# Group-normalised eight-head self-attention with output projection and residual over a batch

A Trainium2 kernel in raw Bass, and a series of changes to it. Each change is traced through the code, then its result is given.

The code implies C = 512 and T = 2304, so each batch has 4 head pairs, 24 blocks of 384 queries, 18 key tiles, and 54 two-step slots per pair. In `stream`, tensor computes scores, scalar exponentiates them into an eight-slot `probs` ring, gpsimd adds up denominators, and tensor multiplies by the values into `oacc`. There the q, k and v products, the group statistics and the denominator broadcasts (`finish`) share one bank, `pool_bank`: `batch_plan` places them in slots, `stream_uses` numbers them by completion, and `bank_for` makes each use wait until the one before it is freed. Vector normalises each block and sync sends it to `att` in DRAM; `projection` reads `att` back and adds the residual. The engines are ordered only by counting semaphores, and the statistics and normalised input of the next batch are made during the current one.

## The inputs

The reference program's inputs, by name, type and shape:

~~~text
x: float32 [4, 512, 48, 48]
L0_conv_gn_w: float32 [512]
L0_conv_gn_b: float32 [512]
L0_conv_qkv_w: float32 [1536, 512]
L0_conv_qkv_b: float32 [1536]
L0_conv_proj_w: float32 [512, 512]
L0_conv_proj_b: float32 [512]
~~~

## The kernel

This version passes the check below. Parts that the changes do not touch are left out, as marked.

~~~python
import concourse.bass as bass
from concourse import mybir
from contextlib import ExitStack
def attention_block_program(nc, x, gn_w, gn_b, wqkv_t, bqk, bv, wproj_t, bproj, att, out):
    fp32 = mybir.dt.float32
    fp32r = mybir.dt.float32r
    ALU = mybir.AluOpType
    ACT = mybir.ActivationFunctionType
    AX = mybir.AxisListType
    B, C, T = x.shape
    H = 8
    D = C // H
    CT = C // 128
    GROUP = C // 32
    EPS = 1e-5
    SCALE = float(D) ** -0.5
    PAIRS = H // 2
    N = 384
    CH = T // N
    QT = N // 128
    KT = T // 128
    STEPS = KT * CH
    BSTEPS = PAIRS * STEPS
    GS = 2
    SLOTS = STEPS // GS
    BLOCKS = PAIRS * CH
    BLOCK_SLOTS = KT // GS
    ADDS = KT - 1
    VG = KT // 3
    RING = 8
    PRIMED = 1
    PJ = CH * CT
    XPARTS = 3
    XW = T // XPARTS
    XITEMS = CT * XPARTS
    PIECES = 4
    FIN_AFTER = 2
    AHEAD = KT + 6
    UNIT_KEYS = (256, 512)
    EARLY_Q = 2
    PROBS_PRIMED = AHEAD + 1
    INNER, LAST = range(2)
    PARTS = 4
    SPREAD = (((0, 0, 2), (1, 2, 4)), ((3, 0, 1), (4, 1, 2), (5, 2, 4)), ((6, 0, 1), (7, 1, 2), (8, 2, 4)))
    LAST_OWN_Q = (((0, 0, 2), (1, 2, 4)), ((3, 0, 2), (4, 2, 4)), ((5, 0, 2), (6, 2, 4)), ((7, 0, 2), (8, 2, 4)))
    FINAL_OWN_Q = (((0, 0, 2), (1, 2, 4)), ((4, 0, 1), (6, 1, 2), (8, 2, 3), (10, 3, 4)),
                   ((12, 0, 1), (14, 1, 2), (16, 2, 3), (18, 3, 4)), ((21, 0, 1), (23, 1, 2), (25, 2, 3), (27, 3, 4)))
    LAST_RUNS = ((13, (1, 1, 2)), (16, (1, 1, 1, 1)),
                 *((r + d, n) for r in (21, 30, 39) for d, n in ((0, (1, 1, 2)), (3, (1, 1, 2)), (6, (2, 2)))),
                 *((r, (2, 2)) for r in (48, 50, 52)))
    STATS_AT, STATS_EVERY = 30, 2
    MEAN_SLOT, VAR_SLOT, COEF_SLOT = 29, 38, 41
    COEF_PARTS = 8
    NORM_AT, NORM_EVERY = 18, 2
    COEF_SLOTS = [(PAIRS - 2) * SLOTS + COEF_SLOT + n for n in range(COEF_PARTS)]
    SPLIT_AT = 43
    def kind_of(p):
        return LAST if p == PAIRS - 1 else INNER
    def batch_plan(more_batches):
        before, after = ([[] for _ in range(PAIRS * SLOTS)] for _ in range(2))
        def whole(at, s, key):
            at[s].append((key, 0, PARTS))
        for p in range(PAIRS):
            s0, kind = p * SLOTS, kind_of(p)
            own_q = [("q", p, c) for c in range(EARLY_Q, CH)]
            next_k = [("k", p + 1, c) for c in range(CH)]
            next_q = [("q", p + 1, c) for c in range(EARLY_Q)]
            next_v = [("v", p + 1, g) for g in range(VG)]
            if kind == INNER:
                for n, key in enumerate(own_q + next_k + next_q + next_v):
                    for s, a, b in SPREAD[n % 3]:
                        before[s0 + n // 3 * BLOCK_SLOTS + s].append((key, a, b))
            else:
                for key, parts in zip(own_q, LAST_OWN_Q if more_batches else FINAL_OWN_Q):
                    for s, a, b in parts:
                        before[s0 + s].append((key, a, b))
                if more_batches:
                    for key, (s, parts) in zip(next_k + next_q + next_v, LAST_RUNS):
                        done = 0
                        for n in parts:
                            before[s0 + s].append((key, done, done + n))
                            s, done = s + 1, done + n
            if p == PAIRS - 2 and more_batches:
                whole(before, s0 + MEAN_SLOT, ("groupmean", PAIRS, 0))
                whole(before, s0 + VAR_SLOT, ("groupvar", PAIRS, 0))
            for j in range(CH):
                if (p, j) != (PAIRS - 1, CH - 1):
                    whole(after, s0 + BLOCK_SLOTS * (j + 1) + FIN_AFTER, ("finish", p, j))
        return before, after
    def completed(items):
        return [key for key, _, b in items if b == PARTS]
    PLANS = [batch_plan(True), batch_plan(False)]
    TAIL = ("finish", PAIRS - 1, CH - 1)
    def stream_uses(plan):
        before, after = plan
        keys = [k for i in range(PAIRS * SLOTS) for k in completed(before[i] + after[i])] + [TAIL]
        return {k: n for n, k in enumerate(keys)}
    USES = [stream_uses(plan) for plan in PLANS]
    def prep_numbers(keys):
        return {k: n for n, k in enumerate(k for k in keys if k[0] in "qk")}
    PREPS = [prep_numbers(uses) for uses in USES]
    FIRST_BANKS = 5
# ... lines 103 to 113 left out
    FIRST = first_order()
    FIRST_USES = {k: (n % FIRST_BANKS, n // FIRST_BANKS)
                  for n, k in enumerate(k for k in FIRST if k[0] != "aux")}
    FIRST_PREPS = prep_numbers(FIRST_USES)
    FIRST_UNITS = [k for k in FIRST if k[0] == "aux"]
    def first_count(bank):
        return sum(1 for k, _ in FIRST_USES.values() if k == bank)
    def use(b, last, key):
        return 0, first_count(0) + len(USES[0]) * b + USES[last][key]
    def prep_number(b, last, key):
        return len(FIRST_PREPS) + len(PREPS[0]) * b + PREPS[last][key]
# ... lines 125 to 129 left out
    neg_rows = nc.dram_tensor("neg_rows", (2 * QT, 128), fp32, kind="Internal").ap()
    def ends_block(unit):
        _, qt, kc = unit
        return kc == CH - 1 and qt % QT == QT - 1
    def block_of(unit):
        p, qt, _ = unit
        return p * CH + qt // QT
    with ExitStack() as ctx:
        def sb(name, shape, dt=fp32):
            return ctx.enter_context(nc.sbuf_tensor(name, shape, dt))
        def sem(name):
            return ctx.enter_context(nc.semaphore(name))
# ... lines 142 to 176 left out
        def cols(n):
            return small[:, CT * n:CT * (n + 1)]
# ... lines 179 to 181 left out
        def chunk(c):
            return slice(c * N, (c + 1) * N)
        def unit_keys(kc):
            start = kc // 2 * sum(UNIT_KEYS) + kc % 2 * UNIT_KEYS[0]
            return slice(start, start + UNIT_KEYS[kc % 2])
        def head(e):
            return slice(e * D, (e + 1) * D)
        def pair_bias(bias, p):
            return bias[:, p % PAIRS * 2:p % PAIRS * 2 + 1]
        def prob(s):
            return probs[:, s % RING * 2 * N:(s % RING + 1) * 2 * N]
        proj_sb = probs[:, 0:2 * CT * N].rearrange("p (o n) -> p o n", n=N)
        def xres(i):
            return probs[:, CT * N * (2 + i):CT * N * (3 + i)].rearrange("p (o n) -> p o n", n=N)
        def four(buf):
            return buf[:, 0:CT * N].rearrange("p (k n) -> p k n", n=N)
# ... lines 198 to 202 left out
        scores = ctx.enter_context(nc.psum_tensor("scores", [128, 2, 2, 512], fp32))
        oacc = ctx.enter_context(nc.psum_tensor("oacc", [128, 512], fp32))
        aux_banks = ctx.enter_context(nc.psum_tensor("aux_banks", [128, 2, 512], fp32))
        pool_bank = ctx.enter_context(nc.psum_tensor("pool_bank", [128, 512], fp32))
        def bank(u):
            k = u[0]
            return pool_bank[:, :] if k == 0 else scores[:, (k - 1) // 2, (k - 1) % 2, :]
# ... lines 210 to 257 left out
        block = ctx.enter_context(nc.Block())
        def first_batch(k):
            return k == 0
        def wait_full(engine, u):
            engine.wait_ge(bank_full[u[0]], u[1] + 1)
        def wait_free(engine, u):
            engine.wait_ge(bank_free[u[0]], u[1] + 1)
        def units_done(b, s):
            return AHEAD + BSTEPS * b + s + 1
        def fin_steps(j):
            t = GS * (BLOCK_SLOTS * (j + 1) + FIN_AFTER) + GS
            return [t, t + 1, t + 2, t + 4]
        def pieces_at():
            at = {}
            for p in range(PAIRS):
                for j in range(CH):
                    if (p, j) != (PAIRS - 1, CH - 1):
                        for i, t in enumerate(fin_steps(j)):
                            at.setdefault(p * STEPS + t, []).append((p * CH + j, i))
            return at
        PIECES_AT = pieces_at()
        def put_at():
            return {p * STEPS + fin_steps(j)[-1]: p * CH + j for p in range(PAIRS) for j in range(CH)
                    if (p, j) != (PAIRS - 1, CH - 1)}
        PUT_AT = put_at()
        LAST_S0 = (PAIRS - 1) * STEPS
        STATS_S0 = (PAIRS - 2) * STEPS
        STATS_STEPS = {STATS_S0 + STATS_AT + STATS_EVERY * n: n for n in range(XITEMS)}
        NORM_STEPS = {LAST_S0 + NORM_AT + NORM_EVERY * n: n for n in range(XITEMS)}
        @block.sync
        def _(sp):
            def load_weights(dst, p, col, signal):
                for i in range(2):
                    src = wqkv_t.rearrange("(k c) h n -> c k h n", c=128)[:, :, bass.ds(2 * p + i, 1), col:col + D]
                    sp.dma_start(dst[:, :, head(i)], src.rearrange("c k h n -> c k (h n)")).then_inc(signal, 16)
            def load_x(b, m):
                if m < XITEMS:
                    i, part = m // XPARTS, m % XPARTS
                else:
                    part, i = (m - XITEMS) // CT, (m - XITEMS) % CT
                buf = m % XPARTS
                sp.dma_start(xtile[:, buf, :], x[bass.ds(b, 1), i * 128:(i + 1) * 128, part * XW:(part + 1) * XW]
                             .rearrange("b c t -> (b c) t")).then_inc(x_in[buf], 16)
# ... lines 301 to 311 left out
            def put_block(b, blk):
                p, j = blk // CH, blk % CH
                sp.wait_ge(o_normed, PRIMED + BLOCKS * b + blk + 1)
                sp.dma_start(att[p, :, chunk(j)], o_norm[:, :]).then_inc(att_out, 16)
            def stream(b, last):
                before, _ = PLANS[last]
                nb = b + 1
                for s in range(BSTEPS):
                    p, t = s // STEPS, s % STEPS
                    kind = kind_of(p)
                    if s == STATS_S0 and not last:
                        sp.wait_ge(xn_ready, XITEMS * (b + 1))
                        for m in range(XPARTS):
                            load_x(nb, m)
                    if s in STATS_STEPS and not last:
                        n = STATS_STEPS[s]
                        sp.wait_ge(stats_taken, XITEMS * (b + 1) + n + 1)
                        load_x(nb, n + XPARTS)
                    if s in NORM_STEPS and not last and NORM_STEPS[s] + XPARTS < XITEMS:
                        n = NORM_STEPS[s]
                        sp.wait_ge(xn_ready, XITEMS * (b + 1) + n + 1)
                        load_x(nb, XITEMS + n + XPARTS)
                    unit = unit_at(s, last)
                    if unit is not None and ends_block(unit):
                        blk = block_of(unit)
                        send_max(BLOCKS * b + blk, blk)
                    if s in PUT_AT:
                        blk = PUT_AT[s]
                        put_block(b, blk)
                        if blk == BLOCKS - 4:
                            sp.wait_ge(xn_ready, XITEMS * (b + 1 if last else b + 2))
                            sp.wait_ge(att_out, PRIMED + 16 * (BLOCKS * b + blk + 1))
                            load_att(b, 0)
                            load_att(b, 1)
                        elif blk == BLOCKS - 2:
                            sp.wait_ge(att_out, PRIMED + 16 * (BLOCKS * b + blk + 1))
                            load_next_att(b, 0)
                    if s % GS < GS - 1:
                        continue
                    for key in completed(before[s // GS]):
                        if key == ("q", p, CH - 1) and not (last and p == PAIRS - 1):
                            wait_full(sp, use(b, last, key))
                            load_weights(wq, (p + 1) % PAIRS, 0, wq_in)
                        elif key == ("k", p + 1, CH - 1) and not (last and p >= PAIRS - 2):
                            wait_full(sp, use(b, last, key))
                            load_weights(wk, (p + 2) % PAIRS, D, wk_in)
                        elif key == ("v", p + 1, VG - 1) and not (last and p >= PAIRS - 2):
                            wait_full(sp, use(b, last, key))
                            load_weights(wv, (p + 2) % PAIRS, 2 * D, wv_in)
            def load_att(b, tc):
                i = tc % 2
                sp.dma_start(att_raw[i], att[:, :, chunk(tc)].rearrange("k c t -> c k t")).then_inc(att_back[i], 16)
            def load_next_att(b, tc):
                sp.wait_ge(att_lo_ready, CT * (CH * b + tc + 1))
                load_att(b, tc + 2)
            def chan(ap, b, tc):
                return ap[bass.ds(b, 1), :, chunk(tc)].rearrange("b (k c) t -> c (b k) t", c=128)
            def projection(b):
                sp.wait_ge(pv_done, PRIMED + BSTEPS * (b + 1))
                sp.wait_ge(added, PRIMED + ADDS * BLOCKS * (b + 1))
                for tc in range(2):
                    sp.dma_start(xres(tc), chan(x, b, tc)).then_inc(xres_in[tc], 16)
                for tc in range(CH):
                    i = tc % 2
                    if tc == 2:
                        sp.wait_ge(att_out, PRIMED + 16 * BLOCKS * (b + 1))
                    if tc + 3 < CH:
                        load_next_att(b, tc + 1)
                    if tc == 1:
                        put_block(b, BLOCKS - 1)
                    sp.wait_ge(out_ready, PRIMED + PJ * b + CT * (tc + 1))
                    sp.dma_start(chan(out, b, tc), xres(i)).then_inc(stored[i], 16)
                    if tc + 2 < CH:
                        sp.wait_ge(stored[i], PRIMED + 16 * (CH // 2 * b + tc // 2 + 1))
                        sp.dma_start(xres(i), chan(x, b, tc + 2)).then_inc(xres_in[i], 16)
            for s in (att_out, stored[0], stored[1]):
                sp.sem_inc(s, PRIMED)
            for i in range(CT):
# ... lines 390 to 405 left out
            def batch(b, last):
                stream(b, last)
                projection(b)
            for b in range(B):
                batch(b, b == B - 1)
            for i in range(2):
                sp.wait_ge(stored[i], PRIMED + 16 * (CH // 2) * B)
            sp.wait_ge(att_out, PRIMED + 16 * BLOCKS * B)
            for par in range(2):
                sp.wait_ge(seeds_in[par], 16 * BLOCKS // 2 * B)
            for signal in (wq_in, wk_in, wv_in):
                sp.wait_ge(signal, 32 * PAIRS * B)
        @block.tensor
        def _(pe):
            mm = nc.tensor.matmul
            def bank_for(u):
                if u[1] > 0:
                    pe.wait_ge(bank_free[u[0]], u[1])
                return bank(u)
            def filled(ins, u):
                ins.then_inc(bank_full[u[0]], 1)
            def prep(w, c, u, since=0, until=PARTS):
                to = bank(u) if since else bank_for(u)
                for k in range(CT * since // PARTS, CT * until // PARTS):
# ... lines 430 to 432 left out
                if until == PARTS:
                    filled(last, u)
            def v_group(vg, u, since=0, until=PARTS):
                to = bank(u) if since else bank_for(u)
                for n in range(3 * CT * since // PARTS, 3 * CT * until // PARTS):
# ... lines 438 to 451 left out
            def group_mean(k, u):
                pe.wait_ge(stats_done, CT * (k + 1))
                filled(mm(bank_for(u)[:, 0:CT], groups[:, :], meanvar[:, :, 0], start=True, stop=True), u)
            def group_var(k, u):
                pe.wait_ge(dev_ready, k + 1)
                filled(mm(bank_for(u)[:, 0:CT], groups[:, :], tmp, start=True, stop=True), u)
            def finish(b, blk, u):
                pe.wait_ge(added, PRIMED + ADDS * (BLOCKS * b + blk + 1))
                to = bank_for(u)
                for e in range(2):
                    last = mm(to[head(e), 0:N], ones[:, :], denom[:, blk % 2, e * N:(e + 1) * N],
                              start=True, stop=True)
                filled(last, u)
# ... lines 465 to 481 left out
            def make_pv(s, b, last):
                p, t = s // STEPS, s % STEPS
                kt = t % KT
                if t == 0 and p > 0:
                    wait_free(pe, use(b, last, ("v", p, VG - 1)))
                pe.wait_ge(probs_ready, PROBS_PRIMED + BSTEPS * b + s + 1)
                if kt == 0:
                    pe.wait_ge(o_saved, PRIMED + BLOCKS * b + p * CH + t // KT)
                for e in range(2):
                    ins = mm(oacc[head(e), 0:N], vals[p % 2][:, kt, head(e)],
                             prob(s)[:, e * N:(e + 1) * N], start=(kt == 0), stop=(kt == KT - 1))
                ins.then_inc(pv_done, 1)
            def unit_of_step(s, b, last):
                unit = unit_at(s, last)
                if unit is None:
                    return
                p, qt, kc = unit
                if kc == 0 and qt % QT == 0:
                    if qt == 0:
                        wait_free(pe, use(b, last, ("k", p, CH - 1)))
                    wait_free(pe, use(b, last, ("q", p, qt // QT)))
                max_unit(AHEAD + BSTEPS * b + s, p, qt, kc)
            def behind(key, since, until, b, last):
                kind, p, i = key
                u = use(b, last, key)
                pairs = PAIRS * b + p
                if kind == "q":
                    if since == 0:
                        pe.wait_ge(wq_in, 32 * (pairs + 1))
                    prep(wq, i, u, since, until)
                elif kind == "k":
                    if since == 0:
                        pe.wait_ge(wk_in, 32 * (pairs + 1))
                    if p == PAIRS and i % 2 == 0:
                        pe.wait_ge(xn_ready, XITEMS * (b + 1) + CT * (i // 2 + 1))
                    prep(wk, i, u, since, until)
                elif kind == "v":
                    if since == 0:
                        pe.wait_ge(wv_in, 32 * (pairs + 1))
                    v_group(i, u, since, until)
                elif kind == "finish":
                    finish(b, p * CH + i, u)
                elif kind == "groupmean":
                    group_mean(b + 1, u)
                else:
                    group_var(b + 1, u)
            def stream(b, last):
                before, after = PLANS[last]
                for i in range(PAIRS * SLOTS):
                    first, second = GS * i, GS * i + 1
                    unit_of_step(first, b, last)
                    make_scores(first, b)
                    make_scores(second, b)
                    unit_of_step(second, b, last)
                    for key, since, until in before[i]:
                        behind(key, since, until, b, last)
                    if i:
                        make_pv(first - 2, b, last)
                        make_pv(first - 1, b, last)
                    for key, since, until in after[i]:
                        behind(key, since, until, b, last)
                make_pv(BSTEPS - 2, b, last)
                make_pv(BSTEPS - 1, b, last)
            def projection(b, last):
                pe.wait_ge(wproj_lo_ready, 1)
                for tc in range(CH):
                    i = tc % 2
                    if tc == 2:
                        finish(b, BLOCKS - 1, use(b, last, TAIL))
                        if not last:
                            wait_free(pe, use(b, last, ("v", PAIRS, VG - 1)))
                    for low in range(2):
                        pe.wait_ge(att_lo_ready if low else att_hi_ready, CT * (CH * b + tc + 1))
                        products = ([(wproj_hi, att_lo[i])] if low
                                    else [(wproj_hi, att_hi[i]), (wproj_lo, att_hi[i])])
                        for ot in range(CT):
                            n = tc * CT + ot
                            if not low and n >= 4:
                                pe.wait_ge(proj_saved, PRIMED + PJ * b + n - 3)
                            for w, a in products:
                                for k in range(CT):
                                    ins = mm(scores[:, n // 2 % 2, n % 2, 0:N], w[:, k, ot * 128:(ot + 1) * 128],
                                             a[:, k, :], start=(not low and w is wproj_hi and k == 0),
                                             stop=(low == 1 and k == CT - 1))
                            if low:
                                ins.then_inc(proj_full, 1)
# ... lines 568 to 570 left out
            for key in FIRST:
# ... lines 572 to 586 left out
                elif kind in ("q", "k"):
                    pe.wait_ge(wq_in if kind == "q" else wk_in, 32)
                    pe.wait_ge(xn_ready, CT * (j // 2 + 1))
                    prep(wq if kind == "q" else wk, j, u)
# ... lines 591 to 604 left out
            def batch(b, last):
                stream(b, last)
                projection(b, last)
# ... lines 608 to 610 left out
        def _(act):
            a = nc.scalar.activation
            def high_part(dst, c, bias, u):
                wait_full(act, u)
                a(dst[:, chunk(c)], bank(u)[:, 0:N], ACT.Identity, bias=bias).then_inc(hi_ready, 1)
# ... lines 616 to 619 left out
            def sqrt(u):
                wait_free(act, u)
                a(root, gvar, ACT.Sqrt).then_inc(root_ready, 1)
            def normalize(n, k):
                part, i = n // CT, n % CT
                to = xn[:, i, part * XW:(part + 1) * XW]
                tile = to
                if not first_batch(k):
                    tile = xtile[:, n % XPARTS, :]
                    act.wait_ge(x_in[n % XPARTS], 16 * (2 * CT * (k - 1) + (XITEMS + n) // XPARTS + 1))
                act.wait_ge(coefs_ready, k + 1)
                a(to, tile, ACT.Identity, scale=next_a[:, i:i + 1], bias=next_b[:, i:i + 1]).then_inc(xn_ready, 1)
            def save_o(b, blk):
                act.wait_ge(pv_done, PRIMED + BSTEPS * b + KT * (blk + 1))
                act.wait_ge(o_normed, PRIMED + BLOCKS * b + blk)
                a(o_raw[:, :], oacc[:, 0:N], ACT.Copy).then_inc(o_saved, 1)
            def att_high(b, tc, rows=slice(0, CT)):
# ... lines 637 to 640 left out
            def exponentials(s, b):
                if s == 0:
                    act.wait_ge(out_ready, PRIMED + PJ * b)
                if s == RING // 2:
                    for i in range(2):
                        act.wait_ge(stored[i], PRIMED + 16 * (CH // 2) * b)
                if s >= RING:
                    gone = s - RING
                    act.wait_ge(pv_done, PRIMED + BSTEPS * b + gone + 1)
                    act.wait_ge(added, PRIMED + ADDS * (BLOCKS * b + gone // KT) + max(1, gone % KT))
                act.wait_ge(scores_full, BSTEPS * b + s + 1)
                a(prob(s).rearrange("p (h n) -> p h n", n=N), scores[:, s % 2, :, 0:N], ACT.Exp,
# ... lines 653 to 664 left out
            def behind(key, b, last):
                kind, p, i = key
                u = use(b, last, key)
                if kind == "q":
                    high_part(q_hi, i, pair_bias(bias_q, p), u)
                elif kind == "k":
                    high_part(k_hi[p % 2], i, pair_bias(bias_k, p), u)
                elif kind == "v":
                    v_group(vals[p % 2], i, u)
                elif kind == "groupvar":
                    sqrt(u)
            def stream(b, last):
                before, after = PLANS[last]
                for i in range(PAIRS * SLOTS):
                    for s in range(GS * i, GS * i + GS):
                        exponentials(s, b)
                    for s in range(GS * i + 2, min(GS * i + 4, BSTEPS)):
                        seed(s, b)
                    for key in completed(before[i]):
                        behind(key, b, last)
                    if i and i % BLOCK_SLOTS == 0:
                        save_o(b, i // BLOCK_SLOTS - 1)
                    for key in completed(after[i]):
                        behind(key, b, last)
                    for s in range(GS * i, GS * i + GS):
                        if s in NORM_STEPS and not last:
                            if NORM_STEPS[s] == 0:
                                wait_full(act, use(b, last, ("q", PAIRS - 1, CH - 1)))
                            normalize(NORM_STEPS[s], b + 1)
                    n = i - (PAIRS - 1) * SLOTS - SPLIT_AT
                    if 0 <= n < CT:
                        att_high(b, 0, slice(n, n + 1))
                save_o(b, BLOCKS - 1)
            def projection(b, last):
                att_high(b, 1)
                act.wait_ge(res_coefs_ready, b + 1)
                for n in range(PJ):
                    act.wait_ge(proj_full, PJ * b + n + 1)
                    if n >= 8:
                        act.wait_ge(out_ready, PRIMED + PJ * b + n - 7)
                    else:
                        act.wait_ge(added, PRIMED + ADDS * BLOCKS * (b + 1) - (RING - 1 - n // 2))
                    a(proj_sb[:, n % 8, :], scores[:, n // 2 % 2, n % 2, 0:N], ACT.Identity,
                      bias=res_b[:, n % CT:n % CT + 1]).then_inc(proj_saved, 1)
                    if n % CT == CT - 1 and n // CT + 2 < CH:
                        att_high(b, n // CT + 2)
                    if n == PJ - 3 and not last:
                        seed(0, b + 1, PRIMED + PJ * b + n + 1)
                    if n == PJ - 1 and not last:
                        seed(1, b + 1, PRIMED + PJ * b + n + 1)
# ... lines 715 to 742 left out
        def _(dve):
            v = nc.vector
            NORM_LINKS = 7
            def low_part(hi, lo, c, bias, u, n):
                dve.wait_ge(hi_ready, n + 1)
                v.scalar_tensor_tensor(lo[:, chunk(c)], bank(u)[:, 0:N], bias, hi[:, chunk(c)].bitcast(fp32),
                                       ALU.add, ALU.subtract).then_inc(bank_free[u[0]], 1)
            def unit_max(n, qt, kc, rows_negated):
                dve.wait_ge(aux_full, n + 1)
# ... lines 752 to 766 left out
            def take_stats(n, k):
                i, part = n // XPARTS, n % XPARTS
                if first_batch(k):
                    tile = xn[:, i, part * XW:(part + 1) * XW]
                    if part == 0:
                        dve.wait_ge(x0_in[i], 16)
                else:
                    tile = xtile[:, part, :]
                    dve.wait_ge(x_in[part], 16 * (2 * CT * (k - 1) + i + 1))
                if part == 0 and (i or not first_batch(k)):
                    dve.wait_ge(stats_done, CT * k + i)
                for c in range(2):
                    last = v.bn_stats(stats[:, 2 * part + c, :], tile[:, c * N:(c + 1) * N])
                last.then_inc(stats_taken, 1)
                if part == XPARTS - 1:
                    dve.wait_ge(stats_taken, XPARTS * (CT * k + i + 1))
                    v.memset(spare[:, :], 0.0)
                    v.bn_aggr(meanvar[:, i, :], stats[:, :, :]).then_inc(stats_done, 1)
            def link(ins, n):
                ins.then_inc(chain, 1)
                dve.wait_ge(chain, n)
            def deviations(k, u):
                at = NORM_LINKS * k
                wait_full(dve, u)
                if not first_batch(k):
                    dve.wait_ge(coefs_ready, k)
                v.tensor_tensor(dev, meanvar[:, :, 0], bank(u)[:, 0:CT], ALU.subtract)
                v.tensor_copy(gmean, bank(u)[:, 0:CT]).then_inc(bank_free[u[0]], 1)
                wait_free(dve, u)
                link(v.tensor_tensor(inv, dev, dev, ALU.mult), at + 1)
                v.tensor_tensor(tmp, inv, meanvar[:, :, 1], ALU.add).then_inc(dev_ready, 1)
            def group_variance(u):
                wait_full(dve, u)
                v.tensor_scalar_add(gvar, bank(u)[:, 0:CT], EPS).then_inc(bank_free[u[0]], 1)
            def coefs(k, part):
                at = NORM_LINKS * k + 1
                if 0 < part < COEF_PARTS - 1:
                    dve.wait_ge(chain, at + part)
                if part == 0:
                    dve.wait_ge(root_ready, k + 1)
                    dve.wait_ge(dev_ready, k + 1)
                    v.reciprocal(inv, root).then_inc(chain, 1)
                elif part == 1:
                    v.tensor_tensor(tmp, inv, inv, ALU.mult).then_inc(chain, 1)
                elif part == 2:
                    v.tensor_tensor(tmp, tmp, gvar, ALU.mult).then_inc(chain, 1)
                elif part == 3:
                    v.tensor_scalar(tmp, tmp, -0.5, 1.5, ALU.mult, ALU.add).then_inc(chain, 1)
                elif part == 4:
                    v.tensor_tensor(inv, inv, tmp, ALU.mult).then_inc(chain, 1)
                elif part == 5:
                    if not first_batch(k):
                        dve.wait_ge(res_coefs_ready, k)
                    v.tensor_tensor(next_a, inv, gw, ALU.mult).then_inc(chain, 1)
                elif part == 6:
                    v.tensor_tensor(tmp, gmean, next_a, ALU.mult).then_inc(shift_ready, 1)
                else:
                    dve.wait_ge(shift_ready, k + 1)
                    v.tensor_tensor(next_b, gb, tmp, ALU.subtract).then_inc(coefs_ready, 1)
            def take_recip(b, blk, u, piece):
                n = BLOCKS * b + blk
                if piece == 0:
                    wait_full(dve, u)
                    dve.wait_ge(cols_ready, PRIMED + n)
                    v.transpose(turned[:, :], bank(u)[:, 0:N]).then_inc(bank_free[u[0]], 1)
                elif piece == 1:
                    wait_free(dve, u)
                    dve.wait_ge(recip_ready, PRIMED + n)
                    v.reciprocal(recip_cols[:, :], turned[:, :].rearrange("p (c r) -> p c r", r=32)[:, :, 0])\
                        .then_inc(cols_ready, 1)
                elif piece == 2:
                    dve.wait_ge(cols_ready, PRIMED + n + 1)
                    dve.wait_ge(o_normed, PRIMED + n)
                    v.transpose(recip[:, :].rearrange("p (c r) -> p c r", r=32),
                                recip_cols[:, :].rearrange("p (c o) -> p c o", o=1)
                                .broadcast_to([128, N // 32, 32])).then_inc(recip_ready, 1)
                else:
                    dve.wait_ge(recip_ready, PRIMED + n + 1)
                    dve.wait_ge(o_saved, PRIMED + n + 1)
                    dve.wait_ge(att_out, PRIMED + 16 * n)
                    v.tensor_tensor(o_norm[:, :], o_raw[:, :], recip[:, :], ALU.mult).then_inc(o_normed, 1)
            def att_low(b, tc, rows=slice(0, CT)):
                i = tc % 2
                dve.wait_ge(att_hi_ready, CT * (CH * b + tc) + rows.stop)
                v.tensor_tensor(att_lo[i][:, rows, :], att_raw[i][:, rows, :], att_hi[i][:, rows, :].bitcast(fp32),
                                ALU.subtract).then_inc(att_lo_ready, rows.stop - rows.start)
            def unit_of_step(s, b, last):
                unit = unit_at(s, last)
                if unit is None:
                    return
                p, qt, kc = unit
                rows = CH * (PAIRS * b + p) + qt // QT
                unit_max(AHEAD + BSTEPS * b + s, qt, kc, rows)
                if ends_block(unit):
                    negate_max(qt // QT, units_done(b, s), rows)
            def behind(key, b, last):
                kind, p, i = key
                u = use(b, last, key)
                if kind == "q":
                    low_part(q_hi, q_lo, i, pair_bias(bias_q, p), u, prep_number(b, last, key))
                elif kind == "k":
                    low_part(k_hi[p % 2], k_lo[p % 2], i, pair_bias(bias_k, p), u,
                             prep_number(b, last, key))
                elif kind == "groupmean":
                    deviations(b + 1, u)
                elif kind == "groupvar":
                    group_variance(u)
            def low_parts(items):
                return [key for key in completed(items) if key[0] in "qk"]
            def stream(b, last):
                before, _ = PLANS[last]
                for i in range(PAIRS * SLOTS + 1):
                    for s in range(GS * i, min(GS * i + GS, BSTEPS)):
                        unit_of_step(s, b, last)
                        if s % GS == 0 and i:
                            for key in low_parts(before[i - 1]):
                                behind(key, b, last)
                        for blk, piece in PIECES_AT.get(s, ()):
                            take_recip(b, blk, use(b, last, ("finish", blk // CH, blk % CH)), piece)
                        if s in STATS_STEPS and not last:
                            take_stats(STATS_STEPS[s], b + 1)
                    if i == PAIRS * SLOTS:
                        for key in low_parts(before[i - 1]):
                            behind(key, b, last)
                    else:
                        for key in completed(before[i]):
                            if key[0] not in "qk":
                                behind(key, b, last)
                    if i in COEF_SLOTS and not last:
                        coefs(b + 1, COEF_SLOTS.index(i))
                    n = i - (PAIRS - 1) * SLOTS - SPLIT_AT - 1
                    if 0 <= n < CT:
                        att_low(b, 0, slice(n, n + 1))
            def projection(b, last):
                att_low(b, 1)
                for n in range(PJ):
                    tc, ot = n // CT, n % CT
                    i = tc % 2
                    if (tc, ot) == (2, 0):
                        for piece in range(PIECES):
                            take_recip(b, BLOCKS - 1, use(b, last, TAIL), piece)
                    if ot == 0 and 0 < tc < CH - 1:
                        att_low(b, tc + 1)
                    if ot == 0:
                        dve.wait_ge(xres_in[i], 16 * (CH // 2 * b + tc // 2 + 1))
                    dve.wait_ge(proj_saved, PRIMED + PJ * b + n + 1)
                    tile = xres(i)[:, ot, :]
                    v.scalar_tensor_tensor(tile, tile, res_a[:, ot:ot + 1], proj_sb[:, n % 8, :],
                                           ALU.mult, ALU.add).then_inc(out_ready, 1)
            for s in (o_normed, out_ready, cols_ready, recip_ready):
                dve.sem_inc(s, PRIMED)
            v.memset(ones[:, :], 1.0).then_inc(consts_made, 1)
            v.memset(neg_max[:, :], 0.0).then_inc(consts_made, 1)
            for n in range(XITEMS):
                take_stats(n, 0)
            deviations(0, FIRST_USES["groupmean", 0, 0])
            group_variance(FIRST_USES["groupvar", 0, 0])
            dve.wait_ge(consts_in, 128)
            for part in range(COEF_PARTS):
                coefs(0, part)
            u = FIRST_USES["bias", 0, 0]
            wait_full(dve, u)
            v.tensor_tensor(pb, pb, bank(u)[:, 0:CT], ALU.add).then_inc(bank_free[u[0]], 1)
            units = 0
            for kind, i, j in FIRST:
                u = FIRST_USES.get((kind, i, j))
                if kind == "q":
                    low_part(q_hi, q_lo, j, pair_bias(bias_q, 0), u, FIRST_PREPS[kind, i, j])
                elif kind == "k":
# ... lines 936 to 942 left out
            v.tensor_tensor(wproj_lo[:, :, :], wproj_full, wproj_hi[:, :, :].bitcast(fp32),
                            ALU.subtract).then_inc(wproj_lo_ready, 1)
            def batch(b, last):
                dve.wait_ge(coefs_ready, b + 1)
                dve.wait_ge(out_ready, PRIMED + PJ * b)
                dve.wait_ge(proj_saved, PRIMED + PJ * b)
                wait_free(dve, FIRST_USES["bias", 0, 0])
                v.tensor_copy(res_a, next_a)
                v.tensor_tensor(res_b, next_b, pb, ALU.add).then_inc(res_coefs_ready, 1)
                stream(b, last)
                projection(b, last)
# ... lines 954 to 956 left out
        def _(pool):
            gp = nc.gpsimd
            def add(s, b):
                kt, blk = s % KT, s // KT
                if kt == 0:
                    return
                pool.wait_ge(probs_ready, PROBS_PRIMED + BSTEPS * b + s + 1)
                acc = denom[:, blk % 2, :]
                if kt == 1:
                    if blk >= 2:
                        pool.wait_ge(o_normed, PRIMED + BLOCKS * b + blk - 1)
                    gp.tensor_tensor(acc, prob(s - 1), prob(s), ALU.add).then_inc(added, 1)
                else:
                    pool.wait_ge(added, PRIMED + ADDS * (BLOCKS * b + blk) + kt - 1)
                    gp.tensor_tensor(acc, acc, prob(s), ALU.add).then_inc(added, 1)
            pool.sem_inc(added, PRIMED)
            gp.memset(groups[:, :], 1.0 / GROUP).then_inc(masks_filled, 1)
            pool.wait_ge(masks_filled, 1)
            gv = groups[:, :].rearrange("p (g c) -> p g c", c=GROUP)
            gp.affine_select(out=gv, in_=gv, compare_op=ALU.is_ge, fill=0.0, base=0,
                             pattern=[[-GROUP, 128 // GROUP], [0, GROUP]], channel_multiplier=1)\
              .then_inc(masks_filled, 1)
            pool.wait_ge(masks_filled, 2)
            gp.affine_select(out=gv, in_=gv, compare_op=ALU.is_ge, fill=0.0, base=GROUP - 1,
                             pattern=[[GROUP, 128 // GROUP], [0, GROUP]], channel_multiplier=-1)\
              .then_inc(consts_made, 2)
            def batch(b):
                pool.wait_ge(o_normed, PRIMED + BLOCKS * b)
                for s in range(BSTEPS):
                    add(s, b)
            for b in range(B):
                batch(b)
def kernel(**inputs):
# ... lines 990 to 994 left out
    B, C, HH, WW = x.shape
    H, CT = 8, C // 128
    D = C // H
    bqkv = np.asarray(inputs["L0_conv_qkv_b"]).reshape(H, 3 * D)
    def columns(v):
        return np.ascontiguousarray(np.asarray(v).reshape(CT, 128).T)
# ... lines 1001 to 1012 left out
    aps = {n: nc.dram_tensor(n, v.shape, mybir.dt.from_np(v.dtype), kind="ExternalInput").ap()
           for n, v in arrays.items()}
    att = nc.dram_tensor("att", (CT, 128, HH * WW), fp32, kind="Internal").ap()
    out = nc.dram_tensor("out", (B, C, HH * WW), fp32, kind="ExternalOutput").ap()
# ... lines 1017 to 1020 left out
~~~

## The check

Each version is built for the chip and then run in the instruction-level simulator with its race detector on. The run must end, and the outputs must be finite and agree with the reference within bounds. A version can fail by a data race (a PSUM bank conflict among them), a semaphore race, a deadlock, NaN or inf, wrong values, a read of memory that it has not written, or a refusal by the build. The simulator fills memory that was never written with NaN and refuses most reads of bytes that still belong to an earlier tile.

## Change 1, to the kernel above

~~~diff
--- before.py
+++ after.py
@@ -43,16 +43,13 @@
     PARTS = 4
     SPREAD = (((0, 0, 2), (1, 2, 4)), ((3, 0, 1), (4, 1, 2), (5, 2, 4)), ((6, 0, 1), (7, 1, 2), (8, 2, 4)))
     LAST_OWN_Q = (((0, 0, 2), (1, 2, 4)), ((3, 0, 2), (4, 2, 4)), ((5, 0, 2), (6, 2, 4)), ((7, 0, 2), (8, 2, 4)))
-    FINAL_OWN_Q = (((0, 0, 2), (1, 2, 4)), ((4, 0, 1), (6, 1, 2), (8, 2, 3), (10, 3, 4)),
-                   ((12, 0, 1), (14, 1, 2), (16, 2, 3), (18, 3, 4)), ((21, 0, 1), (23, 1, 2), (25, 2, 3), (27, 3, 4)))
     LAST_RUNS = ((13, (1, 1, 2)), (16, (1, 1, 1, 1)),
                  *((r + d, n) for r in (21, 30, 39) for d, n in ((0, (1, 1, 2)), (3, (1, 1, 2)), (6, (2, 2)))),
                  *((r, (2, 2)) for r in (48, 50, 52)))
-    STATS_AT, STATS_EVERY = 30, 2
-    MEAN_SLOT, VAR_SLOT, COEF_SLOT = 29, 38, 41
-    COEF_PARTS = 8
+    STATS_AT, STATS_EVERY = 44, 2
+    MEAN_SLOT, VAR_SLOT, COEF_SLOT = 38, 47, 49
     NORM_AT, NORM_EVERY = 18, 2
-    COEF_SLOTS = [(PAIRS - 2) * SLOTS + COEF_SLOT + n for n in range(COEF_PARTS)]
+    COEF_AT = (PAIRS - 2) * SLOTS + COEF_SLOT
     SPLIT_AT = 43
     def kind_of(p):
         return LAST if p == PAIRS - 1 else INNER
@@ -71,7 +68,7 @@
                     for s, a, b in SPREAD[n % 3]:
                         before[s0 + n // 3 * BLOCK_SLOTS + s].append((key, a, b))
             else:
-                for key, parts in zip(own_q, LAST_OWN_Q if more_batches else FINAL_OWN_Q):
+                for key, parts in zip(own_q, LAST_OWN_Q):
                     for s, a, b in parts:
                         before[s0 + s].append((key, a, b))
                 if more_batches:
@@ -266,7 +263,7 @@
             return AHEAD + BSTEPS * b + s + 1
         def fin_steps(j):
             t = GS * (BLOCK_SLOTS * (j + 1) + FIN_AFTER) + GS
-            return [t, t + 1, t + 2, t + 4]
+            return [t + i for i in range(PIECES)]
         def pieces_at():
             at = {}
             for p in range(PAIRS):
@@ -527,6 +524,7 @@
                     group_var(b + 1, u)
             def stream(b, last):
                 before, after = PLANS[last]
+                pe.wait_ge(proj_saved, PRIMED + PJ * b)
                 for i in range(PAIRS * SLOTS):
                     first, second = GS * i, GS * i + 1
                     unit_of_step(first, b, last)
@@ -546,7 +544,7 @@
                 pe.wait_ge(wproj_lo_ready, 1)
                 for tc in range(CH):
                     i = tc % 2
-                    if tc == 2:
+                    if tc == 1:
                         finish(b, BLOCKS - 1, use(b, last, TAIL))
                         if not last:
                             wait_free(pe, use(b, last, ("v", PAIRS, VG - 1)))
@@ -798,31 +796,22 @@
             def group_variance(u):
                 wait_full(dve, u)
                 v.tensor_scalar_add(gvar, bank(u)[:, 0:CT], EPS).then_inc(bank_free[u[0]], 1)
-            def coefs(k, part):
+            def coefs(k):
                 at = NORM_LINKS * k + 1
-                if 0 < part < COEF_PARTS - 1:
-                    dve.wait_ge(chain, at + part)
-                if part == 0:
-                    dve.wait_ge(root_ready, k + 1)
-                    dve.wait_ge(dev_ready, k + 1)
-                    v.reciprocal(inv, root).then_inc(chain, 1)
-                elif part == 1:
-                    v.tensor_tensor(tmp, inv, inv, ALU.mult).then_inc(chain, 1)
-                elif part == 2:
-                    v.tensor_tensor(tmp, tmp, gvar, ALU.mult).then_inc(chain, 1)
-                elif part == 3:
-                    v.tensor_scalar(tmp, tmp, -0.5, 1.5, ALU.mult, ALU.add).then_inc(chain, 1)
-                elif part == 4:
-                    v.tensor_tensor(inv, inv, tmp, ALU.mult).then_inc(chain, 1)
-                elif part == 5:
-                    if not first_batch(k):
-                        dve.wait_ge(res_coefs_ready, k)
-                    v.tensor_tensor(next_a, inv, gw, ALU.mult).then_inc(chain, 1)
-                elif part == 6:
-                    v.tensor_tensor(tmp, gmean, next_a, ALU.mult).then_inc(shift_ready, 1)
-                else:
-                    dve.wait_ge(shift_ready, k + 1)
-                    v.tensor_tensor(next_b, gb, tmp, ALU.subtract).then_inc(coefs_ready, 1)
+                dve.wait_ge(root_ready, k + 1)
+                dve.wait_ge(dev_ready, k + 1)
+                link(v.reciprocal(inv, root), at + 1)
+                link(v.tensor_tensor(tmp, inv, inv, ALU.mult), at + 2)
+                link(v.tensor_tensor(tmp, tmp, gvar, ALU.mult), at + 3)
+                link(v.tensor_scalar(tmp, tmp, -0.5, 1.5, ALU.mult, ALU.add), at + 4)
+                link(v.tensor_tensor(inv, inv, tmp, ALU.mult), at + 5)
+                if not first_batch(k):
+                    dve.wait_ge(res_coefs_ready, k)
+                v.tensor_tensor(next_a, inv, gw, ALU.mult).then_inc(chain, 1)
+                dve.wait_ge(chain, at + 6)
+                v.tensor_tensor(tmp, gmean, next_a, ALU.mult).then_inc(shift_ready, 1)
+                dve.wait_ge(shift_ready, k + 1)
+                v.tensor_tensor(next_b, gb, tmp, ALU.subtract).then_inc(coefs_ready, 1)
             def take_recip(b, blk, u, piece):
                 n = BLOCKS * b + blk
                 if piece == 0:
@@ -892,19 +881,18 @@
                         for key in completed(before[i]):
                             if key[0] not in "qk":
                                 behind(key, b, last)
-                    if i in COEF_SLOTS and not last:
-                        coefs(b + 1, COEF_SLOTS.index(i))
+                    if i == COEF_AT and not last:
+                        coefs(b + 1)
                     n = i - (PAIRS - 1) * SLOTS - SPLIT_AT - 1
                     if 0 <= n < CT:
                         att_low(b, 0, slice(n, n + 1))
             def projection(b, last):
                 att_low(b, 1)
+                for piece in range(PIECES):
+                    take_recip(b, BLOCKS - 1, use(b, last, TAIL), piece)
                 for n in range(PJ):
                     tc, ot = n // CT, n % CT
                     i = tc % 2
-                    if (tc, ot) == (2, 0):
-                        for piece in range(PIECES):
-                            take_recip(b, BLOCKS - 1, use(b, last, TAIL), piece)
                     if ot == 0 and 0 < tc < CH - 1:
                         att_low(b, tc + 1)
                     if ot == 0:
@@ -922,8 +910,7 @@
             deviations(0, FIRST_USES["groupmean", 0, 0])
             group_variance(FIRST_USES["groupvar", 0, 0])
             dve.wait_ge(consts_in, 128)
-            for part in range(COEF_PARTS):
-                coefs(0, part)
+            coefs(0)
             u = FIRST_USES["bias", 0, 0]
             wait_full(dve, u)
             v.tensor_tensor(pb, pb, bank(u)[:, 0:CT], ALU.add).then_inc(bank_free[u[0]], 1)
~~~

The change drops `FINAL_OWN_Q`, moves the next batch's statistics and coefficients later, runs `coefs` in one call, closes up `fin_steps`, and moves the last block's `finish` and `take_recip` earlier, with a new `proj_saved` wait. Two things are to be checked: whether `take_recip` for `TAIL` waits on nothing queued behind it, and whether `groupmean`, `groupvar` and `coefs` run after their inputs and before `normalize`.

Vector's `projection` runs `att_low(b, 1)` and then four pieces for block 23. Piece 0 needs `TAIL` filled, which tensor does at `tc == 1`. Before it stand only products n = 0 to 3, which have no `proj_saved` wait and use chunk 0, split during slots 43 to 47 of the last pair. Piece 3 needs scalar's closing `save_o` and 23 puts in `att_out`, the last issued at step 99 of pair 3. None of these waits for vector's later `out_ready`. The new `proj_saved` wait has the count that vector's `batch` already awaits, and all 24 products are issued ahead of it.

Statistics run at steps 44 to 66 of pair 2, slots 22 to 33, with loads begun at `STATS_S0`. `groupmean` is in slot 38 and `groupvar` in slot 47. Both are 2 modulo 9, where `SPREAD` has no part, and precede that slot's `finish`. `deviations` raises `dev_ready` in slot 38, `sqrt` follows vector's free in slot 47, and `coefs` runs in slot 49. Its six `chain` increments plus one in `deviations` make `NORM_LINKS`. `normalize` begins at step 18 of pair 3, behind `coefs_ready`.

Verdict: it passes the check.

Result: the version passed the check.

## Change 2, to the kernel above

~~~diff
--- before.py
+++ after.py
@@ -60,6 +60,8 @@
         before, after = ([[] for _ in range(PAIRS * SLOTS)] for _ in range(2))
         def whole(at, s, key):
             at[s].append((key, 0, PARTS))
+        def part(s, key, since, until):
+            (before if since else after)[s].append((key, since, until))
         for p in range(PAIRS):
             s0, kind = p * SLOTS, kind_of(p)
             own_q = [("q", p, c) for c in range(EARLY_Q, CH)]
@@ -69,16 +71,16 @@
             if kind == INNER:
                 for n, key in enumerate(own_q + next_k + next_q + next_v):
                     for s, a, b in SPREAD[n % 3]:
-                        before[s0 + n // 3 * BLOCK_SLOTS + s].append((key, a, b))
+                        part(s0 + n // 3 * BLOCK_SLOTS + s, key, a, b)
             else:
                 for key, parts in zip(own_q, LAST_OWN_Q if more_batches else FINAL_OWN_Q):
                     for s, a, b in parts:
-                        before[s0 + s].append((key, a, b))
+                        part(s0 + s, key, a, b)
                 if more_batches:
                     for key, (s, parts) in zip(next_k + next_q + next_v, LAST_RUNS):
                         done = 0
                         for n in parts:
-                            before[s0 + s].append((key, done, done + n))
+                            part(s0 + s, key, done, done + n)
                             s, done = s + 1, done + n
             if p == PAIRS - 2 and more_batches:
                 whole(before, s0 + MEAN_SLOT, ("groupmean", PAIRS, 0))
@@ -527,6 +529,7 @@
                     group_var(b + 1, u)
             def stream(b, last):
                 before, after = PLANS[last]
+                pe.wait_ge(proj_saved, PRIMED + PJ * b)
                 for i in range(PAIRS * SLOTS):
                     first, second = GS * i, GS * i + 1
                     unit_of_step(first, b, last)
@@ -546,7 +549,7 @@
                 pe.wait_ge(wproj_lo_ready, 1)
                 for tc in range(CH):
                     i = tc % 2
-                    if tc == 2:
+                    if tc == 1:
                         finish(b, BLOCKS - 1, use(b, last, TAIL))
                         if not last:
                             wait_free(pe, use(b, last, ("v", PAIRS, VG - 1)))
~~~

The change moves the first part of every split q, k and v item from `before` to `after`, makes tensor's `stream` wait on `proj_saved`, and issues the last `finish` at `tc == 1`. Two things are to be checked: whether no other use of `pool_bank` falls between an item's first and last parts, and whether `finish` for `TAIL` can complete while vector's `take_recip` stays at `(2, 0)`.

`SPREAD` puts first parts at offsets 0, 3 and 6 of each nine slots and the rest at 1, at 4 and 5, and at 7 and 8. `finish`, `groupmean` (29) and `groupvar` (38) sit at offset 2. In the last pair, `LAST_OWN_Q` fills slots 0-1, 3-4, 5-6 and 7-8, the runs fill 13-19, 21-28, 30-37, 39-46 and 48-53, and `finish` comes at 2, 11, 20, 29, 38 and 47. `FINAL_OWN_Q` avoids the same slots. A first part now follows its slot's `make_pv` calls, and its next part is in a later slot's `before`, so no other bank use enters. The completing parts of these items all remain in `before`, so `completed` and the numbers from `stream_uses` are unchanged.

At `tc == 1`, `finish` waits for `added` and for the preceding bank uses, all freed by stream work. Nothing reuses the bank until the next batch. Vector reaches `(2, 0)` after n = 0 to 7, which need `proj_saved` for eight products, both `xres` loads that sync issued first, and, for `att_low(b, 2)`, chunk 2 of `att`, whose load sync issued in `stream`. Sync's `put_block` at `tc == 1` then gets its `o_normed`.

Verdict: it passes the check.

Result: the version passed the check.

## Change 3, on top of change 2

~~~diff
--- before.py
+++ after.py
@@ -80,7 +80,7 @@
                     for key, (s, parts) in zip(next_k + next_q + next_v, LAST_RUNS):
                         done = 0
                         for n in parts:
-                            part(s0 + s, key, done, done + n)
+                            before[s0 + s].append((key, done, done + n))
                             s, done = s + 1, done + n
             if p == PAIRS - 2 and more_batches:
                 whole(before, s0 + MEAN_SLOT, ("groupmean", PAIRS, 0))
@@ -268,7 +268,7 @@
             return AHEAD + BSTEPS * b + s + 1
         def fin_steps(j):
             t = GS * (BLOCK_SLOTS * (j + 1) + FIN_AFTER) + GS
-            return [t, t + 1, t + 2, t + 4]
+            return [t + i for i in range(PIECES)]
         def pieces_at():
             at = {}
             for p in range(PAIRS):
@@ -529,7 +529,6 @@
                     group_var(b + 1, u)
             def stream(b, last):
                 before, after = PLANS[last]
-                pe.wait_ge(proj_saved, PRIMED + PJ * b)
                 for i in range(PAIRS * SLOTS):
                     first, second = GS * i, GS * i + 1
                     unit_of_step(first, b, last)
@@ -549,7 +548,7 @@
                 pe.wait_ge(wproj_lo_ready, 1)
                 for tc in range(CH):
                     i = tc % 2
-                    if tc == 1:
+                    if tc == 2:
                         finish(b, BLOCKS - 1, use(b, last, TAIL))
                         if not last:
                             wait_free(pe, use(b, last, ("v", PAIRS, VG - 1)))
~~~

The change returns the `LAST_RUNS` first parts to `before`, makes the four `fin_steps` consecutive, removes tensor's `proj_saved` wait in `stream`, and puts the last `finish` back at `tc == 2`. Two things are to be checked: whether other waits keep `scores` from being overwritten before the projection is saved, and whether `PIECES_AT` and `PUT_AT` still agree on when `o_norm` is written and sent.

Projection outputs n = 20 and 21 lie in `scores[:, 0]`, and n = 22 and 23 in `scores[:, 1]`. Scalar calls `seed(0, b + 1, PRIMED + PJ * b + n + 1)` at `n == PJ - 3` and the matching `seed(1, ...)` at `n == PJ - 1`, so their counts are 22 and 24 saves. `exponentials` reads steps 0 and 1 from these same halves. The kernel above passes with these calls and opens tensor's `stream` with no `proj_saved` wait; the diff alters neither them nor tensor's order of `projection` before the next `stream`. The removed wait was a second guard.

With t = 18(j + 1) + 6, both tables derive from `fin_steps`: pieces run at t to t + 3 and `PUT_AT` is t + 3, the step of piece 3. `put_block` awaits that block's `o_normed`, and the next piece 3 awaits its `att_out`, so `o_norm` cannot be overwritten while being sent. Block 20 goes out at step 63 of the last pair, after normalization's last step, 40. The `LAST_RUNS` items span slots 13-19, 21-28, 30-37, 39-46 and 48-53, clear of every `finish`.

Verdict: it passes the check.

Result: the version passed the check.

## Change 4, on top of change 1

~~~diff
--- before.py
+++ after.py
@@ -42,14 +42,14 @@
     INNER, LAST = range(2)
     PARTS = 4
     SPREAD = (((0, 0, 2), (1, 2, 4)), ((3, 0, 1), (4, 1, 2), (5, 2, 4)), ((6, 0, 1), (7, 1, 2), (8, 2, 4)))
-    LAST_OWN_Q = (((0, 0, 2), (1, 2, 4)), ((3, 0, 2), (4, 2, 4)), ((5, 0, 2), (6, 2, 4)), ((7, 0, 2), (8, 2, 4)))
-    LAST_RUNS = ((13, (1, 1, 2)), (16, (1, 1, 1, 1)),
-                 *((r + d, n) for r in (21, 30, 39) for d, n in ((0, (1, 1, 2)), (3, (1, 1, 2)), (6, (2, 2)))),
-                 *((r, (2, 2)) for r in (48, 50, 52)))
-    STATS_AT, STATS_EVERY = 44, 2
-    MEAN_SLOT, VAR_SLOT, COEF_SLOT = 38, 47, 49
-    NORM_AT, NORM_EVERY = 18, 2
-    COEF_AT = (PAIRS - 2) * SLOTS + COEF_SLOT
+    LAST_OWN_Q = (0, 1, 3, 4)
+    LAST_NEXT_K = (24, 25, 27, 28, 31, 32)
+    LAST_NEXT_Q = (33, 34)
+    LAST_NEXT_V = (35, 36, 37, 39, 40, 41)
+    STATS_AT, STATS_EVERY = 1, 2
+    MEAN_SLOT, VAR_SLOT, COEF_SLOT = 13, 15, 18
+    NORM_AT, NORM_EVERY = 39, 2
+    COEF_AT = (PAIRS - 1) * (T // 128) * (T // N) // GS + COEF_SLOT
     SPLIT_AT = 43
     def kind_of(p):
         return LAST if p == PAIRS - 1 else INNER
@@ -68,18 +68,13 @@
                     for s, a, b in SPREAD[n % 3]:
                         before[s0 + n // 3 * BLOCK_SLOTS + s].append((key, a, b))
             else:
-                for key, parts in zip(own_q, LAST_OWN_Q):
-                    for s, a, b in parts:
-                        before[s0 + s].append((key, a, b))
+                chunks = list(zip(own_q, LAST_OWN_Q))
                 if more_batches:
-                    for key, (s, parts) in zip(next_k + next_q + next_v, LAST_RUNS):
-                        done = 0
-                        for n in parts:
-                            before[s0 + s].append((key, done, done + n))
-                            s, done = s + 1, done + n
-            if p == PAIRS - 2 and more_batches:
-                whole(before, s0 + MEAN_SLOT, ("groupmean", PAIRS, 0))
-                whole(before, s0 + VAR_SLOT, ("groupvar", PAIRS, 0))
+                    chunks += [*zip(next_k, LAST_NEXT_K), *zip(next_q, LAST_NEXT_Q), *zip(next_v, LAST_NEXT_V)]
+                    whole(before, s0 + MEAN_SLOT, ("groupmean", p + 1, 0))
+                    whole(before, s0 + VAR_SLOT, ("groupvar", p + 1, 0))
+                for key, s in chunks:
+                    whole(before, s0 + s, key)
             for j in range(CH):
                 if (p, j) != (PAIRS - 1, CH - 1):
                     whole(after, s0 + BLOCK_SLOTS * (j + 1) + FIN_AFTER, ("finish", p, j))
@@ -278,8 +273,7 @@
                     if (p, j) != (PAIRS - 1, CH - 1)}
         PUT_AT = put_at()
         LAST_S0 = (PAIRS - 1) * STEPS
-        STATS_S0 = (PAIRS - 2) * STEPS
-        STATS_STEPS = {STATS_S0 + STATS_AT + STATS_EVERY * n: n for n in range(XITEMS)}
+        STATS_STEPS = {LAST_S0 + STATS_AT + STATS_EVERY * n: n for n in range(XITEMS)}
         NORM_STEPS = {LAST_S0 + NORM_AT + NORM_EVERY * n: n for n in range(XITEMS)}
         @block.sync
         def _(sp):
@@ -316,7 +310,7 @@
                 for s in range(BSTEPS):
                     p, t = s // STEPS, s % STEPS
                     kind = kind_of(p)
-                    if s == STATS_S0 and not last:
+                    if s == LAST_S0 and not last:
                         sp.wait_ge(xn_ready, XITEMS * (b + 1))
                         for m in range(XPARTS):
                             load_x(nb, m)
@@ -374,7 +368,7 @@
                         sp.wait_ge(att_out, PRIMED + 16 * BLOCKS * (b + 1))
                     if tc + 3 < CH:
                         load_next_att(b, tc + 1)
-                    if tc == 1:
+                    if tc == 0:
                         put_block(b, BLOCKS - 1)
                     sp.wait_ge(out_ready, PRIMED + PJ * b + CT * (tc + 1))
                     sp.dma_start(chan(out, b, tc), xres(i)).then_inc(stored[i], 16)
@@ -860,27 +854,21 @@
                     deviations(b + 1, u)
                 elif kind == "groupvar":
                     group_variance(u)
-            def low_parts(items):
-                return [key for key in completed(items) if key[0] in "qk"]
             def stream(b, last):
                 before, _ = PLANS[last]
                 for i in range(PAIRS * SLOTS + 1):
                     for s in range(GS * i, min(GS * i + GS, BSTEPS)):
                         unit_of_step(s, b, last)
                         if s % GS == 0 and i:
-                            for key in low_parts(before[i - 1]):
+                            for key in completed(before[i - 1]):
                                 behind(key, b, last)
                         for blk, piece in PIECES_AT.get(s, ()):
                             take_recip(b, blk, use(b, last, ("finish", blk // CH, blk % CH)), piece)
                         if s in STATS_STEPS and not last:
                             take_stats(STATS_STEPS[s], b + 1)
                     if i == PAIRS * SLOTS:
-                        for key in low_parts(before[i - 1]):
+                        for key in completed(before[i - 1]):
                             behind(key, b, last)
-                    else:
-                        for key in completed(before[i]):
-                            if key[0] not in "qk":
-                                behind(key, b, last)
                     if i == COEF_AT and not last:
                         coefs(b + 1)
                     n = i - (PAIRS - 1) * SLOTS - SPLIT_AT - 1
~~~

The change gives the last pair whole items at listed slots, moves the next batch's statistics and coefficients into that pair and its normalization later within it, defers vector's `groupmean` and `groupvar` work by a slot, and calls the last `put_block` at `tc == 0`. Two things are to be checked: whether every `load_x` that `normalize` needs precedes sync's `xn_ready` wait at `BLOCKS - 4`, and whether `groupvar`'s waits form no cycle across engines.

Count steps and slots within the last pair. `load_x` fills three buffers at step 0, continues at statistics steps 1 to 23, and makes its last nine loads at steps 39 to 55. Sync's `xn_ready` wait follows block 20's put at step 63. Scalar's twelfth `normalize` is at step 61, slot 30, so all its loads are already queued. The k items in slots 24, 27 and 31 need 4, 8 and 12 tiles, normalized by slots 22, 26 and 30.

`groupmean` (slot 13) follows the last statistics in slot 11. Vector's `deviations` in slot 14 raises `dev_ready`, so tensor can fill `groupvar` in slot 15. Scalar then parks in `sqrt` until vector's `group_variance` in slot 16, which follows `unit_of_step(32)`. Tensor issues that unit at the top of slot 16, after `make_pv` of steps 28 and 29, whose exponentials scalar made in slot 14. No edge returns to the parked `sqrt`. `coefs` in slot 18 precedes step 39.

The put at `tc == 0` awaits pieces that vector runs directly after `att_low(b, 1)`, fed by tensor's `finish`; neither needs a later transfer.

Verdict: it passes the check.

Result: the version passed the check.

## Change 5, on top of change 1

~~~diff
--- before.py
+++ after.py
@@ -43,6 +43,8 @@
     PARTS = 4
     SPREAD = (((0, 0, 2), (1, 2, 4)), ((3, 0, 1), (4, 1, 2), (5, 2, 4)), ((6, 0, 1), (7, 1, 2), (8, 2, 4)))
     LAST_OWN_Q = (((0, 0, 2), (1, 2, 4)), ((3, 0, 2), (4, 2, 4)), ((5, 0, 2), (6, 2, 4)), ((7, 0, 2), (8, 2, 4)))
+    FINAL_OWN_Q = (((0, 0, 1), (1, 1, 2), (3, 2, 3), (4, 3, 4)), ((5, 0, 1), (6, 1, 2), (7, 2, 3), (8, 3, 4)),
+                   ((12, 0, 1), (14, 1, 2), (16, 2, 3), (18, 3, 4)), ((21, 0, 1), (23, 1, 2), (25, 2, 3), (27, 3, 4)))
     LAST_RUNS = ((13, (1, 1, 2)), (16, (1, 1, 1, 1)),
                  *((r + d, n) for r in (21, 30, 39) for d, n in ((0, (1, 1, 2)), (3, (1, 1, 2)), (6, (2, 2)))),
                  *((r, (2, 2)) for r in (48, 50, 52)))
@@ -374,7 +376,7 @@
                         sp.wait_ge(att_out, PRIMED + 16 * BLOCKS * (b + 1))
                     if tc + 3 < CH:
                         load_next_att(b, tc + 1)
-                    if tc == 1:
+                    if tc == 0:
                         put_block(b, BLOCKS - 1)
                     sp.wait_ge(out_ready, PRIMED + PJ * b + CT * (tc + 1))
                     sp.dma_start(chan(out, b, tc), xres(i)).then_inc(stored[i], 16)
~~~

The change defines a `FINAL_OWN_Q` table and moves sync's `put_block` for the last block from `tc == 1` to `tc == 0` in `projection`. Two things are to be checked: whether the `o_normed` count that `put_block` awaits is reached without any transfer sync issues after it, and whether the plans from `batch_plan` keep each q item's parts contiguous on `pool_bank`.

At `tc == 0`, sync first runs `load_next_att(b, 1)`, which waits for vector's `att_low(b, 1)`. Chunk 1, which that reads, was loaded after block 20's put in `stream`. `put_block` then waits for `o_normed` at `PRIMED` + 24b + 24. Vector runs block 23's four pieces immediately after `att_low(b, 1)`, ahead of its loop over n. Piece 0 needs tensor's `finish` at `tc == 1`, which follows only products n = 0 to 3 on chunk 0. Piece 3 needs `o_saved` and `att_out` for 23 puts, all issued by step 99 of the last pair. What sync holds behind the put is the store of output chunk 0, the refill of `xres(0)` and the later chunks' transfers, and none of them feeds these pieces.

`batch_plan` reads `zip(own_q, LAST_OWN_Q)` for every batch; `FINAL_OWN_Q` is defined but appears in no expression. Both plans therefore put the last pair's four own q items in slots 0-1, 3-4, 5-6 and 7-8. The `finish` of the preceding pair's last block is in slot 2 and the next in slot 11. No bank use divides an item, and the numbers from `stream_uses` follow tensor's order.

Verdict: it passes the check.

Result: the version passed the check.

## Change 6, to the kernel above

~~~diff
--- before.py
+++ after.py
@@ -60,6 +60,8 @@
         before, after = ([[] for _ in range(PAIRS * SLOTS)] for _ in range(2))
         def whole(at, s, key):
             at[s].append((key, 0, PARTS))
+        def part(s, key, since, until):
+            (before if since else after)[s].append((key, since, until))
         for p in range(PAIRS):
             s0, kind = p * SLOTS, kind_of(p)
             own_q = [("q", p, c) for c in range(EARLY_Q, CH)]
@@ -71,14 +73,14 @@
                     for s, a, b in SPREAD[n % 3]:
                         before[s0 + n // 3 * BLOCK_SLOTS + s].append((key, a, b))
             else:
-                for key, parts in zip(own_q, LAST_OWN_Q if more_batches else FINAL_OWN_Q):
+                for key, parts in zip(own_q, LAST_OWN_Q):
                     for s, a, b in parts:
                         before[s0 + s].append((key, a, b))
                 if more_batches:
                     for key, (s, parts) in zip(next_k + next_q + next_v, LAST_RUNS):
                         done = 0
                         for n in parts:
-                            before[s0 + s].append((key, done, done + n))
+                            part(s0 + s, key, done, done + n)
                             s, done = s + 1, done + n
             if p == PAIRS - 2 and more_batches:
                 whole(before, s0 + MEAN_SLOT, ("groupmean", PAIRS, 0))
~~~

The change makes the final batch use `LAST_OWN_Q` in place of `FINAL_OWN_Q`, and moves the first part of each `LAST_RUNS` item from `before` to `after` in its slot. Two things are to be checked: whether each item's parts on `pool_bank` stay in order with no `finish` between them, and whether the numbering from `stream_uses` matches the order in which tensor, scalar and vector use the bank.

The moved first parts stand in `after` of slots 13, 16, 21, 24, 27, 30, 33, 36, 39, 42, 45, 48, 50 and 52. Their remaining parts stay in `before` of the following slots, so the items span 13-19, 21-28, 30-37, 39-46 and 48-53. `finish` is in `after` of slots 2, 11, 20, 29, 38 and 47, outside every span. In the final batch `LAST_OWN_Q` occupies 0-1, 3-4, 5-6 and 7-8, which leaves slot 2 to the preceding block's `finish`. No first part shares a slot with a `finish`, so tensor closes each item before opening another.

`completed` keeps only parts ending at `PARTS`, and those of the moved items remain in `before`. `stream_uses` therefore numbers items by completing slot, the order in which tensor opens them. Scalar handles `completed(before[i])` in that slot and vector's `low_parts` in the next, so the free that each following `bank_for` awaits needs no tensor work behind it. The first k item's `xn_ready` wait, now behind slot 13's `make_pv`, needs four tiles, normalized at steps 18 to 24, in slots 9 to 12.

Verdict: it passes the check.

Result: the version passed the check.
